# Mamba, mLSTM and graph-attention block over sixteen sequences in groups

A Trainium2 kernel in raw Bass, and a series of changes to it. Each change is traced through the code, then its result is given.

The kernel handles 16 sequences in eight groups of two, and PE, the scalar and vector engines and the sync queue walk the same static list `ORDER`, which interleaves weight preparation, the Mamba input and scan steps (`a`, `u`), the mLSTM (`x`) and the six-node attention graph (`f`) of different groups. PE writes matmuls into the PSUM banks `MA`, `MB`, `MY`, `FA` and the four banks of `heads`; the scalar and vector engines read them and work in SBUF, while the sync queue moves data. Ordering rests on counted semaphores: `after(eng, name, i, n)` waits until `name` has reached `i * PER[name] + n`, and a target of 0 or less emits no wait. In the scan, `weigh` fills `prd`, `add` sums four units per output chunk into `MY`, and `gather` on the vector engine reads that sum.

## The inputs

The reference program's inputs, by name, type and shape:

~~~text
x: float32 [16, 128, 256]
ctx_1024: float32 [16, 128, 256]
L0_attn_in_proj_w: float32 [1024, 256]
L0_attn_conv_w: float32 [512, 1, 4]
L0_attn_conv_b: float32 [512]
L0_attn_x_proj_w: float32 [96, 512]
L0_attn_dt_proj_w: float32 [512, 64]
L0_attn_dt_proj_b: float32 [512]
L0_attn_dt_ln_w: float32 [64]
L0_attn_b_ln_w: float32 [16]
L0_attn_c_ln_w: float32 [16]
L0_attn_A_log: float32 [512, 16]
L0_attn_D: float32 [512]
L0_attn_out_proj_w: float32 [256, 512]
L0_xattn_igate_kernel: float32 [768, 4]
L0_xattn_igate_bias: float32 [4]
L0_xattn_fgate_kernel: float32 [768, 4]
L0_xattn_fgate_bias: float32 [4]
L0_xattn_outnorm_scale: float32 [256]
L0_ffn_ew: float32 [6, 3]
L0_ffn_act_w: float32 [6]
L0_ffn_We: float32 [20, 256, 256]
L0_ffn_be: float32 [20, 256]
L0_ffn_Wq: float32 [6, 256, 256]
L0_ffn_Wk: float32 [6, 256, 256]
L0_ffn_Wv: float32 [6, 256, 256]
L0_ffn_Wo: float32 [6, 256, 256]
L0_ffn_ln_g: float32 [256]
L0_ffn_ln_b: float32 [256]
~~~

## The kernel

This version passes the check below. Parts that the changes do not touch are left out, as marked.

~~~python
from contextlib import ExitStack
import concourse.bass as bass
from concourse import mybir
F32 = mybir.dt.float32
BF16 = mybir.dt.bfloat16
ALU = mybir.AluOpType
ACT = mybir.ActivationFunctionType
AX = mybir.AxisListType
P = 128
B, L, H = 16, 128, 256
GB = 2
T = GB * L
NG = B // GB
HC = H // P
I = 2 * H
IC = I // P
NS = 16
R = 64
XH, XD = 4, 64
XP = XD + 1
NODES, EDGES = 6, 20
FH, FD = 8, 32
HPC = P // FD
BIG = 1e30
LN_EPS, RMS_EPS, HEAD_EPS, OUT_EPS = 1e-5, 1e-6, 1e-6, 1e-6
PAIRS = NS // 4
NPAIR = NS // 2
GF = 32
GROWS = GF + XH
UNITS = 2 * IC * PAIRS
PRDS = 5
STEPS = GB * HC
GRAPH = []
# ... lines 34 to 39 left out
F_STEPS = []
# ... lines 41 to 46 left out
        F_STEPS += [("f", "k", _c + 1)]
    F_STEPS += [("f", "node", _c)]
F_STEPS += [("f", "out", 0)]
FSLOTS = len(F_STEPS)
A_STEPS = [("a", "in", k) for k in range(11)]
U_STEPS = []
for _k in range(UNITS + 1):
    if _k == 0:
        U_STEPS += [("u", "bc", n) for n in range(PAIRS)]
    if _k < UNITS:
        U_STEPS += [("u", "unit", _k)]
    else:
        U_STEPS += [("u", "last", 0)]
    if UNITS // 2 - PAIRS <= _k < UNITS // 2:
        U_STEPS += [("u", "bc", _k - UNITS // 2 + 2 * PAIRS)]
    if _k % PAIRS == 2 and _k > PAIRS:
        U_STEPS += [("u", "gather", _k // PAIRS - 1)]
    if _k >= 2:
        U_STEPS += [("u", "add", _k - 2)]
U_STEPS += [("u", "add", UNITS - 1), ("u", "gather", 2 * IC - 1)]
X_STEPS = [("x", "ml", k) for k in range(5)]
for _h in range(XH):
    X_STEPS += [("x", "hs", _h), ("x", "hv", _h)]
X_STEPS += [("x", "norm", 0), ("x", "out", 0), ("x", "out", 1)]
P_STEPS = [("p", "prep", n) for n in range(3 * NODES)]
A_AT = [-50 + 3 * k for k in range(11)]
U_AT = [-18 + 62 * j // len(U_STEPS) for j in range(len(U_STEPS))]
X_AT = [43 + 23 * k // len(X_STEPS) for k in range(len(X_STEPS))]
P_AT = [-80 + 3 * k for k in range(len(P_STEPS))]
AT = (("a", A_STEPS, A_AT), ("u", U_STEPS, U_AT), ("x", X_STEPS, X_AT))
ORDER = [(FSLOTS * g + n, 0, g, n, step) for g in range(NG) for n, step in enumerate(F_STEPS)]
for _rank, (_name, _steps, _at) in enumerate(AT):
    ORDER += [(FSLOTS * (g - 1) + at, 1 + _rank, g, n, step)
              for g in range(NG) for n, (step, at) in enumerate(zip(_steps, _at))]
ORDER += [(at, 4, 0, n, step) for n, (step, at) in enumerate(zip(P_STEPS, P_AT))]
ORDER = [(step, g) for _, _, g, _, step in sorted(ORDER)]
V_CONVB, V_DTB, V_D, V_CONVW, V_ALOG = 0, 4, 8, 12, 28
V_NORM = V_ALOG + IC * NS
V_GBI = V_NORM + 1
V_BE = V_GBI + 1
V_EW = V_BE + EDGES * HC
V_ACTW = V_EW + NODES * 3
NV = V_ACTW + NODES
C_ID, C_MEAN, C_SEL, C_LO, C_CAUSAL = 0, P, 2 * P, 2 * P + 2 * NS, 2 * P + 2 * NS + 1
NC_ = C_CAUSAL + P
PER = dict(
    x_loaded=16, xr_loaded=16, c_loaded=32, out_stored=16, bc_stored=32,
    **{f"bs_in{q}": 32 for q in range(PAIRS)}, **{f"cs_in{q}": 32 for q in range(PAIRS)},
    ln1_rows=1, xnT_ps=1, xnT_ready=1,
    inproj_ps=4, inproj_read=4,
    tanh_u=1, tanh_g=1,
    conv_done=1, u_ready=1,
    xproj_ps=1, xsq=1, meansq_ps=1, rms_rstd=1, xdn_ready=1,
    dt_ps=2, dt_read=2, sp_tail=1, dt_ready=1, dtu_ready=1,
    decay=UNITS, inflow=UNITS, state=UNITS, outflow=UNITS, ysum=UNITS,
    y_read=8, y_ready=4,
    outproj_ps=1, x1_ready=1, ln_var2=1, ln_rstd2=1, ln2_rows=1,
    ctxT_ps=1, ctxT_ready=1, qT_ps=1, qT_ready=1,
    gate_ps=1, gate_read=1, gate_tail=1, gates_ready=1, gates_ps=1, gates_rows=1,
    sT_ps=XH, dT_ready=XH, cT_ready=XH, h_ps=XH, h_read=XH, em_ready=1,
    ln_var1=1, ln_rstd1=1, hvar=1, hrstd=1,
    x2_ready=1, ln_var3=1, ln_rstd3=1, ln3_rows=1, n0T_ps=1, n0T_ready=1,
    q_ps=NODES, k_ps=NODES, v_ps=NODES, q_read=NODES, k_read=NODES, v_ready=NODES,
    smax_ps=NODES, smax_read=NODES, maxT_ps=NODES, maxT_ready=NODES,
    score_ps=NODES, prob=NODES * STEPS, attn_ps=NODES * HC,
    den_inv=NODES * HC, attn_ready=NODES * HC, node_ps=NODES, node_ready=NODES,
    rows_ps=1, rows_read=1, ln_var4=1, ln_rstd4=1, out_ready=1,
    vec_a=16, vec_m=26, vec_f=6, act_a=4, act_m=5, act_f=2 * NODES + 1,
)
PRE = ["stats_seen", "in_loaded", "win_loaded", "const_loaded", "pool_consts", "pool_zeros", "vec_consts", "prep_ps", "prep_read",
       "prep_vec", "prep_bias_ps", "prep_bias", "w_loaded", "w_used", "setup_act"]
def build(nc, x, ctx_in, consts, vecs, rowvecs, w_in, w_x, w_dt, w_out, w_gate, w_edge, w_edgeT, w_node, out):
    bc_rows = nc.dram_tensor("bc_rows", (2, 2, NPAIR, 2, T), F32, kind="Internal").ap()
    with ExitStack() as es:
        def sb(name, shape, dt=F32):
            return es.enter_context(nc.sbuf_tensor(name, shape, dt))
        sig = {n: es.enter_context(nc.semaphore(n)) for n in [*PER, *PRE]}
        cst = sb("cst", [P, NC_])
        vec = sb("vec", [P, NV])
        rowv = sb("rowv", [P, 3, H])
        ident = cst[:, C_ID:C_ID + P]
        ident_bf = sb("ident_bf", [P, P], BF16)
        negsel_bf = sb("negsel_bf", [P, STEPS], BF16)
        strip = sb("strip", [P, STEPS])
        negid = sb("negid", [P, XH])
        causal = sb("causal", [P, P], BF16)
        ones = sb("ones", [P, L])
        win = sb("win", [P, HC, 2 * I])
# ... lines 135 to 186 left out
        SLOT = {-1: 0, 0: 1, 1: 2, 2: 3, 3: 4, 4: 2, 5: 4}
# ... lines 188 to 200 left out
        MA, MB, MY, FA = [es.enter_context(nc.psum_tensor(f"ps{j}", [P, 512], F32)) for j in range(4)]
        heads = es.enter_context(nc.psum_tensor("heads", [P, HPC, 512], F32))
        X0, X1, X2, X3 = [heads[:, j, :] for j in range(HPC)]
        AT_BANK = (FA[:], X0)
# ... lines 205 to 208 left out
        def after(eng, name, i, n):
            value = i * PER[name] + n
            if value > 0:
                eng.wait_ge(sig[name], value)
        def walk(steps):
            for (kind, name, n), group in ORDER:
                if kind + name in steps:
                    steps[kind + name](group, n)
        class Chain:
            def __init__(self, eng, name):
                self.eng, self.name, self.i, self.n = eng, name, 0, 0
            def start(self, i):
                self.i, self.n = i, 0
            def mark(self, ins):
                ins.then_inc(sig[self.name], 1)
                self.n += 1
                return self.n
            def wait(self, n):
                after(self.eng, self.name, self.i, n)
            def link(self, ins):
                self.wait(self.mark(ins))
            def end(self):
                assert self.n == PER[self.name], (self.name, self.n)
        @block.sync
        def _(sp):
            def load(dst, src, name):
                sp.dma_start(dst, src).then_inc(sig[name], 16)
            def load_x(i):
                after(sp, "ln1_rows", i - 1, 1)
                sp.dma_start(xin[:], x[bass.ds(i * GB, GB)].rearrange("b t h -> t b h")).then_inc(sig["x_loaded"], 16)
            def load_xr(i):
                after(sp, "out_ready", i - 2, 1)
                sp.dma_start(xr[i % 2][:], x[bass.ds(i * GB, GB)].rearrange("b t h -> t b h")
                             ).then_inc(sig["xr_loaded"], 16)
            def load_ctx(i):
                after(sp, "h_ps", i - 1, XH)
                if i == 0:
                    sp.wait_ge(sig["pool_consts"], 1)
                for b in range(GB):
                    sp.dma_start(vaug[:, b, :, 0:XD], ctx_in[i * GB + b].rearrange("t (h d) -> t h d", h=XH)
                                 ).then_inc(sig["c_loaded"], 16)
            def load_weights(c):
                g = GRAPH[c]
                if c >= 1:
                    sp.wait_ge(sig["w_used"], c)
                for n, src in (("eqT", w_edgeT[g["eq"]]), ("ekT", w_edgeT[g["ek"]]), ("evT", w_edgeT[g["ev"]]),
                               ("e", w_edge[g["eq"]]), ("q", w_node[0, c]), ("k", w_node[1, c]),
                               ("v", w_node[2, c]), ("o", w_node[3, c])):
                    sp.dma_start(stage[n], src).then_inc(sig["w_loaded"], 16)
            def prep(_, n):
                if n % 3 == 2 and n // 3 + 1 < NODES:
                    load_weights(n // 3 + 1)
            def mamba_in(i, step):
                if step == 2 and i + 1 < NG:
                    load_x(i + 1)
                if step == 9:
                    after(sp, "xdn_ready", i, 1)
                    after(sp, "outflow", i - 2, UNITS)
                    for j in range(2):
                        sp.dma_start(bc_rows[i % 2, j].rearrange("n a t -> (n a) t"),
                                     xdn[R + 32 * j:R + 32 * j + NS, :]).then_inc(sig["bc_stored"], 16)
# ... lines 270 to 280 left out
            def mlstm_out(i, step):
                if step == 0 and i + 1 < NG:
                    load_ctx(i + 1)
            def ffn_out(i, _):
                after(sp, "out_ready", i, 1)
                sp.dma_start(out[bass.ds(i * GB, GB)].rearrange("b t h -> t b h"), orow).then_inc(sig["out_stored"], 16)
                if i + 2 < NG:
                    load_xr(i + 2)
# ... lines 289 to 304 left out
        def _(pe):
            mm, tr = nc.tensor.matmul, nc.tensor.transpose
            def prep(_, n):
# ... lines 308 to 335 left out
                last.then_inc(sig["prep_bias_ps"], 1)
            def rows_to_T(bank, src):
                for a in range(HC):
                    for b in range(GB):
                        last = tr(bank[:, a * T + b * L:a * T + (b + 1) * L], src[:, b, a * P:(a + 1) * P], ident)
                return last
            def mamba_in(i, step):
                if step == 1:
                    after(pe, "ln1_rows", i, 1)
                    after(pe, "dt_read", i - 1, 2)
                    rows_to_T(MA, rows).then_inc(sig["xnT_ps"], 1)
                if step in (2, 3, 4, 5):
                    j = step - 2
                    if j == 0:
                        after(pe, "xnT_ready", i, 1)
                    else:
                        after(pe, "inproj_read", i, j)
                    for a in range(2):
                        m = 2 * j + a
                        for k in range(HC):
                            last = mm(MA[:, a * T:(a + 1) * T], win[:, k, m * P:(m + 1) * P], xnT[:, k, :],
                                      start=(k == 0), stop=(k == HC - 1))
                    last.then_inc(sig["inproj_ps"], 1)
                if step == 7:
                    if i == 0:
                        pe.wait_ge(sig["const_loaded"], 16 * 5)
                    after(pe, "inproj_read", i, 4)
                    after(pe, "u_ready", i, 1)
                    for k in range(IC):
                        last = mm(MA[:, 0:T], wx[:, k, :], u[i % 2][:, k, :], start=(k == 0), stop=(k == IC - 1))
                    last.then_inc(sig["xproj_ps"], 1)
                if step == 8:
                    after(pe, "xsq", i, 1)
                    mm(MA[:, T:2 * T], cst[:, C_MEAN:C_MEAN + P], xsq, start=True,
                       stop=True).then_inc(sig["meansq_ps"], 1)
                if step == 9:
                    after(pe, "xdn_ready", i, 1)
                    for j in range(2):
                        if j:
                            after(pe, "dt_read", i, 1)
                        for a in range(2):
                            m = 2 * j + a
                            last = mm(MA[:, a * T:(a + 1) * T], wdt[:, m * P:(m + 1) * P], xdn[0:R, :],
                                      start=True, stop=True)
                        last.then_inc(sig["dt_ps"], 1)
            def add(i, k):
                m, q = k // PAIRS, k % PAIRS
                if q == 0:
                    after(pe, "y_read", i, m)
                after(pe, "outflow", i, k + 1)
                for a in range(2):
                    last = mm(MY[:, 0:T], ident, prd[(i * UNITS + k) % PRDS][:, a, :],
                              start=(q == 0 and a == 0), stop=(q == PAIRS - 1 and a == 1))
                last.then_inc(sig["ysum"], 1)
            def mlstm(i, step):
                if step == 0:
                    after(pe, "c_loaded", i, 32)
                    after(pe, "n0T_ready", i - 1, 1)
                    for h in range(XH):
                        r0, at = h % 2 * XD, h // 2 * T
                        for b in range(GB):
                            last = mm(MB[r0:r0 + XD, at + b * L:at + (b + 1) * L], vaug[:, b, h, 0:XD], ident,
                                      start=True, stop=True, tile_position=(0, r0))
                    last.then_inc(sig["ctxT_ps"], 1)
                if step == 1:
                    after(pe, "ctxT_ready", i, 1)
                    after(pe, "y_ready", i, 4)
                    for b in range(GB):
                        for k in range(IC):
                            last = mm(MB[:, b * H:(b + 1) * H], gate[i % 2][:, k, b * L:(b + 1) * L], wout[:, k, :],
                                      start=(k == 0), stop=(k == IC - 1))
                    last.then_inc(sig["outproj_ps"], 1)
                if step == 2:
                    after(pe, "ln2_rows", i, 1)
                    rows_to_T(MB, mrow).then_inc(sig["qT_ps"], 1)
                if step == 3:
                    after(pe, "qT_ready", i, 1)
                    for k in range(3 * HC):
                        src = mqT if k < HC else ctxT
                        last = mm(MB[0:GROWS, 0:T], wgate[:, k, :], src[:, k % HC, :],
                                  start=(k == 0), stop=(k == 3 * HC - 1))
                    last.then_inc(sig["gate_ps"], 1)
                if step == 4:
                    after(pe, "gates_ready", i, 1)
                    for j, src in enumerate((grow, gtop)):
                        for b in range(GB):
                            last = tr(MB[:, (j * GB + b) * XH:(j * GB + b + 1) * XH], src[:, b * L:(b + 1) * L],
                                      cst[0:XH, C_ID:C_ID + XH])
                    last.then_inc(sig["gates_ps"], 1)
            def head_scores(i, h):
                hp, rs = h // 2, slice(h % 2 * XD, (h % 2 + 1) * XD)
                if h == 0:
                    after(pe, "gates_rows", i, 1)
                else:
                    after(pe, "h_read", i, h)
                mm(MB[:, 0:T], negid[0:XH, h:h + 1].broadcast_to([XH, P]), gmax, start=True, stop=False)
                mm(MB[:, 0:T], ident_bf[:], causal[:].unsqueeze(1).broadcast_to([P, GB, L]), start=False, stop=True)
                for b in range(GB):
                    last = mm(MB[:, T + b * L:T + (b + 1) * L], ctxT[rs, hp, b * L:(b + 1) * L],
                              mqT[rs, hp, b * L:(b + 1) * L], start=True, stop=True, tile_position=(h % 2 * XD, 0))
                last.then_inc(sig["sT_ps"], 1)
            def head_values(i, h):
                after(pe, "cT_ready", i, h + 1)
                for b in range(GB):
                    last = mm(MB[:, b * XP:(b + 1) * XP], cT[:, h % 2, b, :], vaug[:, b, h, :], start=True, stop=True)
                last.then_inc(sig["h_ps"], 1)
            def mlstm_out(i, step):
                if step == 0:
                    return
                after(pe, "ln3_rows", i, 1)
                rows_to_T(MB, mrow).then_inc(sig["n0T_ps"], 1)
            def project(bank, w, src, done):
                for a in range(HC):
                    for k in range(HC):
                        last = mm(bank[:, a * T:(a + 1) * T], w[:, k, a * P:(a + 1) * P], src[:, k, :],
                                  start=(k == 0), stop=(k == HC - 1))
                last.then_inc(sig[done], 1)
            def keys(i, c):
                if c == 0:
                    after(pe, "n0T_ready", i, 1)
                project(X2, wk_f[c], node[SLOT[GRAPH[c]["k"]]], "k_ps")
            def queries(i, c):
                if c >= 1:
                    after(pe, "node_ready", i, c)
                project(FA, wq_f[c], node[SLOT[GRAPH[c]["q"]]], "q_ps")
            def values(i, c):
                if i == 0 and c == 0:
                    pe.wait_ge(sig["prep_bias"], 2 * NODES)
                for b in range(GB):
                    for k in range(HC):
                        last = mm(X3[:, b * H:(b + 1) * H], node[SLOT[GRAPH[c]["v"]]][:, k, b * L:(b + 1) * L],
                                  wv_f[c][:, k, :], start=(k == 0), stop=(k == HC - 1))
                last.then_inc(sig["v_ps"], 1)
            def strips(s):
                m, b = s // GB, s % GB
                for h in range(HPC):
                    rs = slice(FD * h, FD * (h + 1))
                    yield h, rs, (rs, m, slice(b * L, (b + 1) * L)), slice(s * L, (s + 1) * L)
# ... lines 474 to 483 left out
            def node_score(i, c):
                after(pe, "smax_read", i, c + 1)
                tr(FA[:, 0:P], mx[:], ident).then_inc(sig["maxT_ps"], 1)
                for s in range(STEPS):
                    for h, rs, at, to in strips(s):
# ... lines 489 to 509 left out
            def node_edge(i, c):
                src = node[SLOT[GRAPH[c]["q"]]]
                for a in range(HC):
                    for k in range(HC):
                        mm(X1[:, a * T:(a + 1) * T], we_f[c][:, k, a * P:(a + 1) * P], src[:, k, :],
                           start=(a == 0 and k == 0), stop=False, skip_group_check=True)
            def node_out(i, c):
                for k in range(HC):
                    after(pe, "attn_ready", i, c * HC + k + 1)
                    for a in range(HC):
                        last = mm(X1[:, a * T:(a + 1) * T], wo_f[c][:, k, a * P:(a + 1) * P], aT[:, k, :],
                                  start=False, stop=(k == HC - 1), skip_group_check=True)
                last.then_inc(sig["node_ps"], 1)
            def ffn_out(i, _):
                after(pe, "node_ready", i, NODES)
                for b in range(GB):
                    for a in range(HC):
                        last = tr(X1[:, b * H + a * P:b * H + (a + 1) * P],
                                  node[SLOT[NODES - 1]][:, a, b * L:(b + 1) * L], ident)
                last.then_inc(sig["rows_ps"], 1)
            pe.wait_ge(sig["in_loaded"], 16 * 2)
# ... lines 531 to 533 left out
            pe.wait_ge(sig["pool_zeros"], 1)
            walk(dict(pprep=prep, ain=mamba_in, uadd=add, xml=mlstm, xhs=head_scores, xhv=head_values, xout=mlstm_out,
                      fk=keys, fq=queries, fv=values, fmax=node_max, fscore=node_score, fattend=node_attend,
                      fedge=node_edge, fnode=node_out, fout=ffn_out))
        @block.scalar
        def _(act):
            fn = nc.scalar.activation
            a_chain, m_chain, f_chain = Chain(act, "act_a"), Chain(act, "act_m"), Chain(act, "act_f")
            def rstd_of(chain, var_sig, done_sig, i, dst):
                after(act, var_sig, i, 1)
                chain.link(fn(dst, dst, ACT.Ln))
                fn(dst, dst, ACT.Exp, scale=-0.5).then_inc(sig[done_sig], 1)
            def prep(_, n):
                c, part = n // 3, n % 3
                if part:
                    return
                for j, (w, e) in enumerate(((wq_f, 0), (wk_f, 1), (wv_f, 2))):
                    act.wait_ge(sig["prep_ps"], 3 * c + j + 1)
                    bank = (X0, X1, X2)[j]
                    fn(w[c][:].rearrange("p a b -> p (a b)"), bank, ACT.Copy,
                       scale=vec[:, V_EW + 3 * c + e:V_EW + 3 * c + e + 1]).then_inc(sig["prep_read"], 1)
            def mamba_in(i, step):
                p = i % 2
                if step == 0:
                    a_chain.start(i)
                    rstd_of(a_chain, "ln_var1", "ln_rstd1", i, rstd[:])
                if step == 1:
                    after(act, "xnT_ps", i, 1)
                    after(act, "dt_ready", i - 1, 1)
                    fn(xnT.rearrange("p a b -> p (a b)"), MA[:], ACT.Copy).then_inc(sig["xnT_ready"], 1)
                if step in (2, 3):
                    j = step - 2
                    after(act, "state", i - 2, UNITS)
                    after(act, "inproj_ps", i, j + 1)
                    for a in range(2):
                        last = fn(hs_pad[p][:, 2 * j + a, :, 1:L + 1],
                                  MA[:, a * T:(a + 1) * T].rearrange("p (b t) -> p b t", b=GB), ACT.Copy)
                    last.then_inc(sig["inproj_read"], 1)
                if step in (4, 5):
                    j = step - 2
                    after(act, "outproj_ps", i - 2, 1)
                    after(act, "inproj_ps", i, j + 1)
                    fn(gate[p][:, 2 * j - 4:2 * j - 2, :].rearrange("p a b -> p (a b)"), MA[:], ACT.Copy,
                       scale=0.5).then_inc(sig["inproj_read"], 1)
                if step == 5:
                    after(act, "inproj_read", i, 4)
                    fn(dt[p][:], gate[p][:], ACT.Tanh).then_inc(sig["tanh_g"], 1)
                    after(act, "conv_done", i, 1)
                    fn(th[:], u[p][:], ACT.Tanh).then_inc(sig["tanh_u"], 1)
                    act.preload_act_table_set("natural_log_exp_and_others")
                if step == 7:
                    after(act, "xproj_ps", i, 1)
                    after(act, "u_ready", i, 1)
                    fn(xsq, MA[:, 0:T], ACT.Square).then_inc(sig["xsq"], 1)
                if step == 8:
                    after(act, "meansq_ps", i, 1)
                    a_chain.link(fn(xrs, MA[:, T:2 * T], ACT.Ln, bias=RMS_EPS))
                    fn(xrs, xrs, ACT.Exp, scale=-0.5).then_inc(sig["rms_rstd"], 1)
                if step == 9:
                    after(act, "xdn_ready", i, 1)
                    for c in range(IC):
                        if c % 2 == 0:
                            after(act, "dt_ps", i, c // 2 + 1)
                        last = fn(dt[p][:, c, :], MA[:, (c % 2) * T:(c % 2 + 1) * T], ACT.Identity,
                                  bias=vec[:, V_DTB + c:V_DTB + c + 1])
                        if c % 2:
                            last.then_inc(sig["dt_read"], 1)
                    after(act, "dt_read", i, 2)
                    a_chain.link(fn(th[:], dt[p][:], ACT.Abs))
                    a_chain.link(fn(th[:], th[:], ACT.Exp, scale=-1.0))
                    fn(th[:], th[:], ACT.Ln, bias=1.0).then_inc(sig["sp_tail"], 1)
                    a_chain.end()
            def unit(i, k):
                hf, c, q = k // (UNITS // 2), k // PAIRS % IC, k % PAIRS
                if k == 0:
                    after(act, "dt_ready", i, 1)
                after(act, "state", i, k - 1)
                for a in range(2):
# ... lines 612 to 616 left out
            def mlstm(i, step):
                if step == 0:
                    m_chain.start(i)
                    after(act, "ctxT_ps", i, 1)
                    fn(ctxT[:].rearrange("p a b -> p (a b)"), MB[:], ACT.Copy).then_inc(sig["ctxT_ready"], 1)
                if step == 1:
                    rstd_of(m_chain, "ln_var2", "ln_rstd2", i, mrstd[:])
                if step == 2:
                    after(act, "qT_ps", i, 1)
                    fn(mqT.rearrange("p a b -> p (a b)"), MB[:], ACT.Copy).then_inc(sig["qT_ready"], 1)
                if step == 3:
                    after(act, "gate_ps", i, 1)
                    fn(grow, MB[0:XH, 0:T], ACT.Identity, bias=vec[0:XH, V_GBI:V_GBI + 1])
                    fn(gfm, MB[GF:GROWS, 0:T], ACT.Identity, bias=vec[GF:GROWS, V_GBI:V_GBI + 1]).then_inc(sig["gate_read"], 1)
                    after(act, "gate_read", i, 1)
                    m_chain.link(fn(gfa, gfm, ACT.Abs))
                    m_chain.link(fn(gfa, gfa, ACT.Exp, scale=-1.0))
                    fn(gfa, gfa, ACT.Ln, bias=1.0).then_inc(sig["gate_tail"], 1)
                if step == 4:
                    after(act, "gates_ps", i, 1)
                    fn(rm[:].rearrange("p a b -> p (a b)"), MB[:, 0:2 * GB * XH], ACT.Copy).then_inc(sig["gates_rows"], 1)
                    after(act, "gates_rows", i, 1)
                    fn(em[:], rm[:, 1, :], ACT.Exp, scale=-1.0).then_inc(sig["em_ready"], 1)
            def head_scores(i, h):
                after(act, "sT_ps", i, h + 1)
                after(act, "cT_ready", i, h - 1)
                for b in range(GB):
                    last = fn(dT[:, h % 2, b, :], MB[:, b * L:(b + 1) * L], ACT.Exp,
                              bias=rm[:, 0, b * XH + h:b * XH + h + 1])
                last.then_inc(sig["dT_ready"], 1)
            def head_norm(i, _):
                rstd_of(m_chain, "hvar", "hrstd", i, hva[:])
            def mlstm_out(i, step):
                if step == 0:
                    rstd_of(m_chain, "ln_var3", "ln_rstd3", i, mrstd[:])
                    return
                after(act, "n0T_ps", i, 1)
                after(act, "k_ps", i - 1, NODES - 1)
                fn(node[0][:].rearrange("p a b -> p (a b)"), MB[:], ACT.Copy).then_inc(sig["n0T_ready"], 1)
                m_chain.end()
            def queries(i, c):
                after(act, "q_ps", i, c + 1)
                for a in range(HC):
                    last = fn(qT[:, a, :], FA[:, a * T:(a + 1) * T], ACT.Identity, bias=fb[:, c, a:a + 1])
                last.then_inc(sig["q_read"], 1)
            def values(i, c):
                after(act, "v_ps", i, c + 1)
                fn(vrow[:].rearrange("p a b -> p (a b)"), X3, ACT.Copy).then_inc(sig["v_ready"], 1)
            def keys(i, c):
                after(act, "k_ps", i, c + 1)
                for a in range(HC):
                    last = fn(kT[:, a, :], X2[:, a * T:(a + 1) * T], ACT.Identity, bias=fb[:, c, 2 + a:3 + a])
                last.then_inc(sig["k_read"], 1)
            def node_score(i, c):
                if c == 0:
                    f_chain.start(i)
                after(act, "maxT_ps", i, c + 1)
                fn(mxT[:], FA[:, 0:P], ACT.Copy).then_inc(sig["maxT_ready"], 1)
                after(act, "score_ps", i, c + 1)
                for s in range(STEPS):
                    fn(pr[s][:], heads[:, :, s * L:(s + 1) * L], ACT.Exp, scale=FD ** -0.5).then_inc(sig["prob"], 1)
            def node_attend(i, cs_):
                c, s = cs_ // STEPS, cs_ % STEPS
                m, b = s // GB, s % GB
                if b == GB - 1:
                    if c == 0 and m == 0:
                        after(act, "out_stored", i - 1, 16)
                    after(act, "attn_ps", i, c * HC + m + 1)
                    f_chain.link(fn(dinv[:, m, :], AT_BANK[m][:, T:2 * T], ACT.Ln))
                    fn(dinv[:, m, :], dinv[:, m, :], ACT.Exp, scale=-1.0).then_inc(sig["den_inv"], 1)
            def node_out(i, c):
                after(act, "node_ps", i, c + 1)
                for a in range(HC):
                    last = fn(node[SLOT[c]][:, a, :], X1[:, a * T:(a + 1) * T], ACT.Identity,
                              bias=fb[:, c, 6 + a:7 + a])
                last.then_inc(sig["node_ready"], 1)
            def ffn_out(i, _):
                rstd_of(f_chain, "ln_var4", "ln_rstd4", i, frstd[:])
                f_chain.end()
# ... lines 696 to 705 left out
        def _(dve):
            v = nc.vector
            a_chain, m_chain, f_chain = Chain(dve, "vec_a"), Chain(dve, "vec_m"), Chain(dve, "vec_f")
            def col(n):
                return vec[:, n:n + 1]
            def setup():
                dve.wait_ge(sig["in_loaded"], 16 * 2)
                v.tensor_copy(ident_bf[:], ident)
                v.tensor_reduce(strip[:], ident.rearrange("p (h s) -> p s h", h=HPC)[:, 0:STEPS, :], AX.X,
                                ALU.add).then_inc(sig["vec_consts"], 1)
                v.tensor_scalar(negid[:], cst[:, C_ID:C_ID + XH], -1.0, None, ALU.mult)
                v.tensor_copy(causal[:], cst[:, C_CAUSAL:C_CAUSAL + P])
# ... lines 718 to 725 left out
            def prep(_, n):
# ... lines 727 to 740 left out
                if part == 2:
                    dve.wait_ge(sig["prep_bias_ps"], 2 * c + 2)
                    dve.wait_ge(sig["prep_vec"], c + 1)
                    v.scalar_tensor_tensor(fb[:, c, 6:8], X3[:, 8:10], col(V_ACTW + c), bias_t[:], ALU.mult,
                                           ALU.add).then_inc(sig["prep_bias"], 1)
                    dve.wait_ge(sig["prep_bias"], 2 * c + 2)
                    dve.sem_inc(sig["w_used"], 1)
            def layer_norm(i, chain, n, src, mean_var, stats, inv, eps, dst):
                for b in range(GB):
                    m = chain.mark(v.bn_stats(stats[:, b, :], src(b)))
# ... lines 751 to 754 left out
                chain.wait(m)
                v.tensor_scalar(inv[:], mean_var[:, :, 1], eps, None, ALU.add).then_inc(sig[f"ln_var{n}"], 1)
                after(dve, f"ln_rstd{n}", i, 1)
                for b in range(GB):
# ... lines 759 to 761 left out
            def mamba_in(i, step):
# ... lines 763 to 782 left out
                if step == 6:
                    after(dve, "tanh_g", i, 1)
                    v.scalar_tensor_tensor(gate[p][:], dt[p][:], 1.0, gate[p][:], ALU.add, ALU.mult)
                    after(dve, "tanh_u", i, 1)
                    v.scalar_tensor_tensor(u[p][:], th[:], 1.0, u[p][:], ALU.add, ALU.mult).then_inc(sig["u_ready"], 1)
                if step == 8:
                    after(dve, "rms_rstd", i, 1)
                    after(dve, "bc_stored", i - 1, 32)
                    v.scalar_tensor_tensor(xdn[:], MA[:, 0:T], col(V_NORM), xrs, ALU.mult,
                                           ALU.mult).then_inc(sig["xdn_ready"], 1)
                if step == 10:
                    after(dve, "sp_tail", i, 1)
                    v.scalar_tensor_tensor(dt[p][:], dt[p][:], 0.0, th[:], ALU.max, ALU.add).then_inc(sig["dt_ready"], 1)
                    after(dve, "dt_ready", i, 1)
                    v.tensor_tensor(dtu[p], dt[p][:].rearrange("p c (b t) -> p c b t", b=GB),
                                    u[p][:].rearrange("p c (b t) -> p c b t", b=GB), ALU.mult).then_inc(sig["dtu_ready"], 1)
                    a_chain.end()
            def feed(i, k):
                hf, c, q = k // (UNITS // 2), k // PAIRS % IC, k % PAIRS
                after(dve, f"bs_in{q}", i, 16 * (hf + 1))
                if k == 0:
                    after(dve, "dtu_ready", i, 1)
                after(dve, "state", i, k - 1)
                v.tensor_tensor(inf[k % 2][:].rearrange("p a (b t) -> p a b t", b=GB),
                                dtu[i % 2][:, c:c + 1, :, :].broadcast_to([P, 2, GB, L]),
                                bs[:, q].rearrange("p a (b t) -> p a b t", b=GB), ALU.mult).then_inc(sig["inflow"], 1)
            def scan(i, k):
                after(dve, "decay", i, k + 1)
                after(dve, "inflow", i, k + 1)
                after(dve, "outflow", i, k - 1)
                v.tensor_tensor_scan(hst[k % 2][:].rearrange("p a b -> p (a b)"),
                                     dec[k % 2][:].rearrange("p a b t -> p (a b t)"),
                                     inf[k % 2][:].rearrange("p a b -> p (a b)"), 0.0, ALU.mult,
                                     ALU.add).then_inc(sig["state"], 1)
            def weigh(i, k):
                hf, q = k // (UNITS // 2), k % PAIRS
                after(dve, "state", i, k + 1)
                after(dve, "ysum", i, k - PRDS + 1)
                after(dve, f"cs_in{q}", i, 16 * (hf + 1))
                v.tensor_tensor(prd[(i * UNITS + k) % PRDS][:], hst[k % 2][:], cs[:, q],
                                ALU.mult).then_inc(sig["outflow"], 1)
            def gather(i, m):
                hf, c = m // IC, m % IC
                uc = u[i % 2][:, c, :]
                after(dve, "ysum", i, (m + 1) * PAIRS)
                if m >= IC:
                    after(dve, "y_read", i, c + 1)
                src = MY[:, 0:T]
                if hf == 0:
                    v.scalar_tensor_tensor(uc, uc, col(V_D + c), src, ALU.mult, ALU.add).then_inc(sig["y_read"], 1)
                else:
                    v.tensor_tensor(uc, uc, src, ALU.add).then_inc(sig["y_read"], 1)
                    after(dve, "y_read", i, m + 1)
                    v.tensor_tensor(gate[i % 2][:, c, :], gate[i % 2][:, c, :], uc, ALU.mult).then_inc(sig["y_ready"], 1)
            def unit(i, k):
                if k == 0:
                    feed(i, 0)
                if k + 1 < UNITS:
                    feed(i, k + 1)
                if k >= 1:
                    weigh(i, k - 1)
                scan(i, k)
            def unit_last(i, _):
                weigh(i, UNITS - 1)
            def mlstm(i, step):
                if step == 1:
                    m_chain.start(i)
                    after(dve, "xr_loaded", i, 16)
                    after(dve, "outproj_ps", i, 1)
                    xi = xr[i % 2]
                    v.tensor_tensor(xi[:].rearrange("p a b -> p (a b)"), xi[:].rearrange("p a b -> p (a b)"), MB[:],
                                    ALU.add).then_inc(sig["x1_ready"], 1)
                    after(dve, "x1_ready", i, 1)
                    layer_norm(i, m_chain, 2, lambda b: xi[:, b, :], mmv, mbn, mrstd, LN_EPS, mrow).then_inc(sig["ln2_rows"], 1)
                if step == 3:
                    after(dve, "gate_tail", i, 1)
                    m_chain.link(v.scalar_tensor_tensor(gfm, gfm, 0.0, gfa, ALU.min, ALU.subtract))
                    for b in range(GB):
                        m = m_chain.mark(v.tensor_tensor_scan(gcum[:, b * L:(b + 1) * L], ones[0:XH, 0:L],
                                                              gfm[:, b * L:(b + 1) * L], 0.0, ALU.mult, ALU.add))
                    m_chain.wait(m)
                    m_chain.link(v.tensor_tensor(grow, grow, gcum, ALU.subtract))
                    for b in range(GB):
                        m = m_chain.mark(v.tensor_tensor_scan(gmax[:, b * L:(b + 1) * L], grow[:, b * L:(b + 1) * L],
                                                              grow[:, b * L:(b + 1) * L], -BIG, ALU.max, ALU.max))
                    m_chain.wait(m)
                    v.tensor_tensor(gtop, gcum, gmax, ALU.add).then_inc(sig["gates_ready"], 1)
            def head_scores(i, h):
                after(dve, "sT_ps", i, h + 1)
                after(dve, "dT_ready", i, h + 1)
                after(dve, "h_ps", i, h - 1)
                v.scalar_tensor_tensor(cT[:, h % 2].rearrange("p b t -> p (b t)"), MB[:, T:2 * T], XD ** -0.5,
                                       dT[:, h % 2].rearrange("p b t -> p (b t)"), ALU.mult,
                                       ALU.mult).then_inc(sig["cT_ready"], 1)
            def head_values(i, h):
                after(dve, "h_ps", i, h + 1)
                v.tensor_copy(hrow[:, :, h, :], MB[:, 0:GB * XP].rearrange("p (b d) -> p b d", b=GB)
                              ).then_inc(sig["h_read"], 1)
            def head_norm(i, _):
                if i == 0:
# ... lines 883 to 895 left out
                m_chain.link(v.tensor_reduce(hva[:], hsq, AX.X, ALU.add))
                v.tensor_scalar(hva[:], hva[:], 1.0 / XD, HEAD_EPS, ALU.mult, ALU.add).then_inc(sig["hvar"], 1)
                after(dve, "hrstd", i, 1)
                m_chain.link(v.tensor_tensor(hn, hn, hva[:].unsqueeze(2).broadcast_to(wide), ALU.mult))
# ... lines 900 to 902 left out
            def mlstm_out(i, step):
                if step == 1:
                    return
                xi = xr[i % 2]
                heads_of = xi[:].rearrange("p b (h d) -> p b h d", h=XH)
                v.tensor_tensor(heads_of, heads_of, hrow[:, :, :, 0:XD], ALU.add).then_inc(sig["x2_ready"], 1)
                after(dve, "x2_ready", i, 1)
                layer_norm(i, m_chain, 3, lambda b: xi[:, b, :], mmv, mbn, mrstd, LN_EPS, mrow).then_inc(sig["ln3_rows"], 1)
                m_chain.end()
            def node_max(i, c):
                after(dve, "smax_ps", i, c + 1)
                v.tensor_reduce(mx[:].rearrange("p (h s) -> p h s", h=HPC)[:, :, 0:STEPS],
                                heads[:].rearrange("p h (s k) -> p h s k", s=STEPS), AX.X, ALU.max
                                ).then_inc(sig["smax_read"], 1)
            def node_attend(i, cs_):
                c, s = cs_ // STEPS, cs_ % STEPS
                m, b = s // GB, s % GB
                if b == GB - 1:
                    after(dve, "den_inv", i, c * HC + m + 1)
                    v.tensor_tensor(aT[:, m, :], AT_BANK[m][:, 0:T], dinv[:, m, :], ALU.mult).then_inc(sig["attn_ready"], 1)
            def ffn_out(i, _):
# ... lines 924 to 929 left out
                f_chain.link(v.tensor_tensor(orow, orow, rowv[:, 2:3, :].broadcast_to([P, GB, H]), ALU.add))
                v.tensor_tensor(orow, orow, xr[i % 2][:], ALU.add).then_inc(sig["out_ready"], 1)
                f_chain.end()
            setup()
# ... lines 934 to 938 left out
        def _(pool):
            g = nc.gpsimd
            g.memset(ones[:], 1.0)
            for j in range(2):
                g.memset(hs_pad[j][:].rearrange("p a b t -> p (a b t)"), 0.0)
            for j in range(2):
                g.memset(dec[j][:].rearrange("p a b t -> p (a b t)"), 0.0)
            g.memset(vaug[:].rearrange("p b h d -> p (b h d)"), 1.0).then_inc(sig["pool_consts"], 1)
            g.memset(mx[:], 0.0).then_inc(sig["pool_zeros"], 1)
def kernel(**inputs):
# ... lines 949 to 952 left out
    def chunks(w):
        return np.ascontiguousarray(w.reshape(-1, P, w.shape[-1]).transpose(1, 0, 2))
    def cols(w):
        return w.reshape(w.shape[0] // P, P, -1).transpose(1, 0, 2).reshape(P, -1)
# ... lines 957 to 981 left out
    def many(w):
        return np.ascontiguousarray(np.swapaxes(w.reshape(*w.shape[:-2], HC, P, H), -3, -2))
# ... lines 984 to 991 left out
    args = {n: nc.dram_tensor(f"in_{n}", w.shape, mybir.dt.from_np(w.dtype), kind="ExternalInput").ap()
            for n, w in arrays.items()}
    out = nc.dram_tensor("out_dram", (B, L, H), F32, kind="ExternalOutput").ap()
# ... lines 995 to 998 left out
~~~

## The check

Each version is built for the chip and then run in the instruction-level simulator with its race detector on. The run must end, and the outputs must be finite and agree with the reference within bounds. A version can fail by a data race (a PSUM bank conflict among them), a semaphore race, a deadlock, NaN or inf, wrong values, a read of memory that it has not written, or a refusal by the build. The simulator fills memory that was never written with NaN and refuses most reads of bytes that still belong to an earlier tile.

## Change 1, to the kernel above

This one passes the check and is taken as given; a later change starts from it.

~~~diff
--- before.py
+++ after.py
@@ -103,7 +103,7 @@
     outproj_ps=1, x1_ready=1, ln_var2=1, ln_rstd2=1, ln2_rows=1,
     ctxT_ps=1, ctxT_ready=1, qT_ps=1, qT_ready=1,
     gate_ps=1, gate_read=1, gate_tail=1, gates_ready=1, gates_ps=1, gates_rows=1,
-    sT_ps=XH, dT_ready=XH, cT_ready=XH, h_ps=XH, h_read=XH, em_ready=1,
+    dbc_ps=XH, sT_ps=XH, dT_ready=XH, cT_ready=XH, h_ps=XH, h_read=XH, em_ready=1,
     ln_var1=1, ln_rstd1=1, hvar=1, hrstd=1,
     x2_ready=1, ln_var3=1, ln_rstd3=1, ln3_rows=1, n0T_ps=1, n0T_ready=1,
     q_ps=NODES, k_ps=NODES, v_ps=NODES, q_read=NODES, k_read=NODES, v_ready=NODES,
~~~

## Change 2, on top of change 1

~~~diff
--- before.py
+++ after.py
@@ -59,10 +59,10 @@
         U_STEPS += [("u", "last", 0)]
     if UNITS // 2 - PAIRS <= _k < UNITS // 2:
         U_STEPS += [("u", "bc", _k - UNITS // 2 + 2 * PAIRS)]
+    if _k >= 2:
+        U_STEPS += [("u", "add", _k - 2)]
     if _k % PAIRS == 2 and _k > PAIRS:
         U_STEPS += [("u", "gather", _k // PAIRS - 1)]
-    if _k >= 2:
-        U_STEPS += [("u", "add", _k - 2)]
 U_STEPS += [("u", "add", UNITS - 1), ("u", "gather", 2 * IC - 1)]
 X_STEPS = [("x", "ml", k) for k in range(5)]
 for _h in range(XH):
@@ -381,10 +381,10 @@
             def add(i, k):
                 m, q = k // PAIRS, k % PAIRS
                 if q == 0:
-                    after(pe, "y_read", i, m)
+                    after(pe, "y_read", i, m - 1)
                 after(pe, "outflow", i, k + 1)
                 for a in range(2):
-                    last = mm(MY[:, 0:T], ident, prd[(i * UNITS + k) % PRDS][:, a, :],
+                    last = mm(MY[:, m % 2 * T:(m % 2 + 1) * T], ident, prd[(i * UNITS + k) % PRDS][:, a, :],
                               start=(q == 0 and a == 0), stop=(q == PAIRS - 1 and a == 1))
                 last.then_inc(sig["ysum"], 1)
             def mlstm(i, step):
@@ -429,7 +429,8 @@
                 else:
                     after(pe, "h_read", i, h)
                 mm(MB[:, 0:T], negid[0:XH, h:h + 1].broadcast_to([XH, P]), gmax, start=True, stop=False)
-                mm(MB[:, 0:T], ident_bf[:], causal[:].unsqueeze(1).broadcast_to([P, GB, L]), start=False, stop=True)
+                mm(MB[:, 0:T], ident_bf[:], causal[:].unsqueeze(1).broadcast_to([P, GB, L]), start=False,
+                   stop=True).then_inc(sig["dbc_ps"], 1)
                 for b in range(GB):
                     last = mm(MB[:, T + b * L:T + (b + 1) * L], ctxT[rs, hp, b * L:(b + 1) * L],
                               mqT[rs, hp, b * L:(b + 1) * L], start=True, stop=True, tile_position=(h % 2 * XD, 0))
@@ -638,7 +639,7 @@
                     after(act, "gates_rows", i, 1)
                     fn(em[:], rm[:, 1, :], ACT.Exp, scale=-1.0).then_inc(sig["em_ready"], 1)
             def head_scores(i, h):
-                after(act, "sT_ps", i, h + 1)
+                after(act, "dbc_ps", i, h + 1)
                 after(act, "cT_ready", i, h - 1)
                 for b in range(GB):
                     last = fn(dT[:, h % 2, b, :], MB[:, b * L:(b + 1) * L], ACT.Exp,
@@ -827,7 +828,7 @@
                 after(dve, "ysum", i, (m + 1) * PAIRS)
                 if m >= IC:
                     after(dve, "y_read", i, c + 1)
-                src = MY[:, 0:T]
+                src = MY[:, m % 2 * T:(m % 2 + 1) * T]
                 if hf == 0:
                     v.scalar_tensor_tensor(uc, uc, col(V_D + c), src, ALU.mult, ALU.add).then_inc(sig["y_read"], 1)
                 else:
~~~

The change alternates `add` and `gather` between halves of `MY`, loosens the `y_read` wait, reorders their steps, and starts the scalar engine's `head_scores` on `dbc_ps`. Two things are to be checked: whether ACT's read of `MB[:, 0:T]` stays apart from PE's score matmuls into that bank, and whether `gather`'s read of `MY` stays apart from PE's writes to its other half.

In `head_scores`, PE's `causal` matmul into `MB[:, 0:T]` now raises `dbc_ps`, and PE's next matmuls write columns 256 to 511 of `MB`. `MB` is `[P, 512]` F32, 2 KiB per partition: one bank. ACT waits for `dbc_ps` and for an earlier head's `cT_ready`, then reads the first half, so nothing separates it from those matmuls. This fault is met later: `head_scores` needs `gates_rows`, which lies behind `outproj_ps`, and that matmul waits for four `y_ready` from gathers 4 to 7.

`MY` is also one bank. In group 0, `add` k = 4 has m = 1 and q = 0; its `y_read` target is 0, so no wait is emitted. Its `outflow` >= 5 comes from `weigh(4)` in unit 5. DVE reaches `gather` m = 0 after unit 6 and waits for `ysum` >= 4, which adds 0 to 3 supply.

So nothing orders the matmuls of adds 4 and 5 into columns 256 to 511 against DVE's read of columns 0 to 255. The Trainium skill, "PSUM — Partial Sum Buffer", states that two engines on one bank and quadrant collide even at disjoint columns.

Verdict: it fails with a data race.

Result: the version failed with a data race.

~~~text
PsumBankConflict: PSUM bank conflict (core 0): DVE READ(ps2) and the earlier PE WRITE(ps2) both use PSUM bank 2, partitions 0-31, and nothing orders them: the earlier instruction is PE instruction #69 and engine DVE is only synchronized with PE instructions through #65. Two engines may not access one 2048-byte PSUM bank within the same 32-partition quadrant at the same time, reads included and whether or not their bytes overlap (here partitions 0-127 on PE and 0-127 on DVE): the bank is one single-ported RAM per partition and the hardware does not arbitrate. On trn2 the NEFF runs to completion and NRT reports TRAINIUM_NC_ERROR_TYPE_PSUM_COLLISION (NRT_EXEC_COMPLETED_WITH_ERR, code 1004), a colliding read can return corrupted data and a colliding Activation or DVE write is mostly dropped; measured for every pairing of a PE write, an Activation read or write and a DVE read or write in one block, clean across quadrants and across banks. Order the two with a semaphore wait, or put them on different banks. (neuron-cc's scheduler fences such pairs, in a pass concourse does not run; Tile serializes the accesses to each PSUM bank.)
[cut]
~~~

## Change 3, to the kernel above

This one passes the check and is taken as given; later changes start from it.

~~~diff
--- before.py
+++ after.py
@@ -69,10 +69,13 @@
     X_STEPS += [("x", "hs", _h), ("x", "hv", _h)]
 X_STEPS += [("x", "norm", 0), ("x", "out", 0), ("x", "out", 1)]
 P_STEPS = [("p", "prep", n) for n in range(3 * NODES)]
-A_AT = [-50 + 3 * k for k in range(11)]
-U_AT = [-18 + 62 * j // len(U_STEPS) for j in range(len(U_STEPS))]
-X_AT = [43 + 23 * k // len(X_STEPS) for k in range(len(X_STEPS))]
-P_AT = [-80 + 3 * k for k in range(len(P_STEPS))]
+A_AT = [-91, -89, -78, -76, -64, -59, -58, -53, -46, -43, -35]
+U_AT = [-43, -40, -37, -37, -32, -31, -31, -29, -29, -26, -26, -24, -24, -23, -23, -23, -20, -20, -19, -18, -15,
+        -14, -13, -13, -12, -9, -9, -8, -4, -3, -2, -2, -2, -1, -1, 0, 0, 3, 3, 3, 4, 7, 10, 11, 11, 11, 12, 14,
+        14, 14, 14, 15, 16, 17, 19, 20, 22, 22, 22, 22, 22, 22, 23, 23, 24, 25, 25, 25, 25, 26, 26, 29, 31, 31,
+        33, 33, 35, 35, 36, 36, 36]
+X_AT = [5, 37, 42, 44, 47, 47, 48, 49, 52, 52, 53, 54, 55, 56, 60, 65]
+P_AT = [-885, -882, -651, -544, -458, -352, -186, -154, -143, -124, -103, -97, -88, -87, -75, -28, -25, -16]
 AT = (("a", A_STEPS, A_AT), ("u", U_STEPS, U_AT), ("x", X_STEPS, X_AT))
 ORDER = [(FSLOTS * g + n, 0, g, n, step) for g in range(NG) for n, step in enumerate(F_STEPS)]
 for _rank, (_name, _steps, _at) in enumerate(AT):
@@ -559,8 +562,7 @@
                     rstd_of(a_chain, "ln_var1", "ln_rstd1", i, rstd[:])
                 if step == 1:
                     after(act, "xnT_ps", i, 1)
-                    after(act, "dt_ready", i - 1, 1)
-                    fn(xnT.rearrange("p a b -> p (a b)"), MA[:], ACT.Copy).then_inc(sig["xnT_ready"], 1)
+                    fn(xnT[:].rearrange("p a b -> p (a b)"), MA[:], ACT.Copy).then_inc(sig["xnT_ready"], 1)
                 if step in (2, 3):
                     j = step - 2
                     after(act, "state", i - 2, UNITS)
@@ -579,18 +581,18 @@
                     after(act, "inproj_read", i, 4)
                     fn(dt[p][:], gate[p][:], ACT.Tanh).then_inc(sig["tanh_g"], 1)
                     after(act, "conv_done", i, 1)
+                    after(act, "dt_ready", i - 1, 1)
                     fn(th[:], u[p][:], ACT.Tanh).then_inc(sig["tanh_u"], 1)
                     act.preload_act_table_set("natural_log_exp_and_others")
                 if step == 7:
                     after(act, "xproj_ps", i, 1)
-                    after(act, "u_ready", i, 1)
                     fn(xsq, MA[:, 0:T], ACT.Square).then_inc(sig["xsq"], 1)
                 if step == 8:
                     after(act, "meansq_ps", i, 1)
                     a_chain.link(fn(xrs, MA[:, T:2 * T], ACT.Ln, bias=RMS_EPS))
                     fn(xrs, xrs, ACT.Exp, scale=-0.5).then_inc(sig["rms_rstd"], 1)
                 if step == 9:
-                    after(act, "xdn_ready", i, 1)
+                    after(act, "u_ready", i, 1)
                     for c in range(IC):
                         if c % 2 == 0:
                             after(act, "dt_ps", i, c // 2 + 1)
~~~

## Change 4, on top of change 3

~~~diff
--- before.py
+++ after.py
@@ -59,10 +59,10 @@
         U_STEPS += [("u", "last", 0)]
     if UNITS // 2 - PAIRS <= _k < UNITS // 2:
         U_STEPS += [("u", "bc", _k - UNITS // 2 + 2 * PAIRS)]
+    if _k >= 2:
+        U_STEPS += [("u", "add", _k - 2)]
     if _k % PAIRS == 2 and _k > PAIRS:
         U_STEPS += [("u", "gather", _k // PAIRS - 1)]
-    if _k >= 2:
-        U_STEPS += [("u", "add", _k - 2)]
 U_STEPS += [("u", "add", UNITS - 1), ("u", "gather", 2 * IC - 1)]
 X_STEPS = [("x", "ml", k) for k in range(5)]
 for _h in range(XH):
@@ -106,7 +106,7 @@
     outproj_ps=1, x1_ready=1, ln_var2=1, ln_rstd2=1, ln2_rows=1,
     ctxT_ps=1, ctxT_ready=1, qT_ps=1, qT_ready=1,
     gate_ps=1, gate_read=1, gate_tail=1, gates_ready=1, gates_ps=1, gates_rows=1,
-    sT_ps=XH, dT_ready=XH, cT_ready=XH, h_ps=XH, h_read=XH, em_ready=1,
+    dbc_ps=XH, sT_ps=XH, dT_ready=XH, cT_ready=XH, h_ps=XH, h_read=XH, em_ready=1,
     ln_var1=1, ln_rstd1=1, hvar=1, hrstd=1,
     x2_ready=1, ln_var3=1, ln_rstd3=1, ln3_rows=1, n0T_ps=1, n0T_ready=1,
     q_ps=NODES, k_ps=NODES, v_ps=NODES, q_read=NODES, k_read=NODES, v_ready=NODES,
@@ -384,10 +384,10 @@
             def add(i, k):
                 m, q = k // PAIRS, k % PAIRS
                 if q == 0:
-                    after(pe, "y_read", i, m)
+                    after(pe, "y_read", i, m - 1)
                 after(pe, "outflow", i, k + 1)
                 for a in range(2):
-                    last = mm(MY[:, 0:T], ident, prd[(i * UNITS + k) % PRDS][:, a, :],
+                    last = mm(MY[:, m % 2 * T:(m % 2 + 1) * T], ident, prd[(i * UNITS + k) % PRDS][:, a, :],
                               start=(q == 0 and a == 0), stop=(q == PAIRS - 1 and a == 1))
                 last.then_inc(sig["ysum"], 1)
             def mlstm(i, step):
@@ -562,7 +562,8 @@
                     rstd_of(a_chain, "ln_var1", "ln_rstd1", i, rstd[:])
                 if step == 1:
                     after(act, "xnT_ps", i, 1)
-                    fn(xnT[:].rearrange("p a b -> p (a b)"), MA[:], ACT.Copy).then_inc(sig["xnT_ready"], 1)
+                    after(act, "dt_ready", i - 1, 1)
+                    fn(xnT.rearrange("p a b -> p (a b)"), MA[:], ACT.Copy).then_inc(sig["xnT_ready"], 1)
                 if step in (2, 3):
                     j = step - 2
                     after(act, "state", i - 2, UNITS)
@@ -581,18 +582,18 @@
                     after(act, "inproj_read", i, 4)
                     fn(dt[p][:], gate[p][:], ACT.Tanh).then_inc(sig["tanh_g"], 1)
                     after(act, "conv_done", i, 1)
-                    after(act, "dt_ready", i - 1, 1)
                     fn(th[:], u[p][:], ACT.Tanh).then_inc(sig["tanh_u"], 1)
                     act.preload_act_table_set("natural_log_exp_and_others")
                 if step == 7:
                     after(act, "xproj_ps", i, 1)
+                    after(act, "u_ready", i, 1)
                     fn(xsq, MA[:, 0:T], ACT.Square).then_inc(sig["xsq"], 1)
                 if step == 8:
                     after(act, "meansq_ps", i, 1)
                     a_chain.link(fn(xrs, MA[:, T:2 * T], ACT.Ln, bias=RMS_EPS))
                     fn(xrs, xrs, ACT.Exp, scale=-0.5).then_inc(sig["rms_rstd"], 1)
                 if step == 9:
-                    after(act, "u_ready", i, 1)
+                    after(act, "xdn_ready", i, 1)
                     for c in range(IC):
                         if c % 2 == 0:
                             after(act, "dt_ps", i, c // 2 + 1)
~~~

The change alternates `add` alone between halves of `MY`, loosens the `y_read` wait, reorders the `add` and `gather` steps, declares `dbc_ps`, and rearranges the scalar engine's `mamba_in` waits. Two things are to be checked: whether PE never writes one half of bank `MY` while `gather` reads the other, and whether `y_read` at `m - 1` protects each half until its previous sum is read, across groups too.

`MY` is `[P, 512]` F32, 2 KiB per partition, so both halves of 256 columns lie in one bank. In group 0, `add` k = 4 has m = 1 and q = 0: `after(pe, "y_read", i, m - 1)` has target 0 and emits nothing. Its other wait, `outflow` >= 5, is met by `weigh(4)` inside DVE's unit 5. DVE runs `gather` m = 0 after unit 6, waiting for `ysum` >= 4, which adds 0 to 3 supply. Nothing orders PE's writes of add 4 to columns 256 to 511 against that read of `MY[:, 0:T]`. The Trainium skill, "PSUM — Partial Sum Buffer", says such accesses collide at disjoint columns too, and a colliding read mostly gets wrong data.

The `y_read` target for sum m counts gathers through m - 2; for m = 0 it is 8i - 1, gathers 0 to 6 of the previous group. That would guard bytes in alternating halves, not the shared bank. `gather` also keeps `src = MY[:, 0:T]`, so for odd m it reads the half its sum is not in. This second fault starts at gather 1, behind gather 0 in DVE's order.

Verdict: it fails with a data race.

Result: the version failed with a data race.

~~~text
PsumBankConflict: PSUM bank conflict (core 0): DVE READ(ps2) and the earlier PE WRITE(ps2) both use PSUM bank 2, partitions 0-31, and nothing orders them: the earlier instruction is PE instruction #151 and engine DVE is only synchronized with PE instructions through #149. Two engines may not access one 2048-byte PSUM bank within the same 32-partition quadrant at the same time, reads included and whether or not their bytes overlap (here partitions 0-127 on PE and 0-127 on DVE): the bank is one single-ported RAM per partition and the hardware does not arbitrate. On trn2 the NEFF runs to completion and NRT reports TRAINIUM_NC_ERROR_TYPE_PSUM_COLLISION (NRT_EXEC_COMPLETED_WITH_ERR, code 1004), a colliding read can return corrupted data and a colliding Activation or DVE write is mostly dropped; measured for every pairing of a PE write, an Activation read or write and a DVE read or write in one block, clean across quadrants and across banks. Order the two with a semaphore wait, or put them on different banks. (neuron-cc's scheduler fences such pairs, in a pass concourse does not run; Tile serializes the accesses to each PSUM bank.)
[cut]
~~~

## Change 5, on top of change 3

~~~diff
--- before.py
+++ after.py
@@ -384,10 +384,10 @@
             def add(i, k):
                 m, q = k // PAIRS, k % PAIRS
                 if q == 0:
-                    after(pe, "y_read", i, m)
+                    after(pe, "y_read", i, m - 1)
                 after(pe, "outflow", i, k + 1)
                 for a in range(2):
-                    last = mm(MY[:, 0:T], ident, prd[(i * UNITS + k) % PRDS][:, a, :],
+                    last = mm(MY[:, m % 2 * T:(m % 2 + 1) * T], ident, prd[(i * UNITS + k) % PRDS][:, a, :],
                               start=(q == 0 and a == 0), stop=(q == PAIRS - 1 and a == 1))
                 last.then_inc(sig["ysum"], 1)
             def mlstm(i, step):
@@ -562,7 +562,8 @@
                     rstd_of(a_chain, "ln_var1", "ln_rstd1", i, rstd[:])
                 if step == 1:
                     after(act, "xnT_ps", i, 1)
-                    fn(xnT[:].rearrange("p a b -> p (a b)"), MA[:], ACT.Copy).then_inc(sig["xnT_ready"], 1)
+                    after(act, "dt_ready", i - 1, 1)
+                    fn(xnT.rearrange("p a b -> p (a b)"), MA[:], ACT.Copy).then_inc(sig["xnT_ready"], 1)
                 if step in (2, 3):
                     j = step - 2
                     after(act, "state", i - 2, UNITS)
@@ -581,18 +582,18 @@
                     after(act, "inproj_read", i, 4)
                     fn(dt[p][:], gate[p][:], ACT.Tanh).then_inc(sig["tanh_g"], 1)
                     after(act, "conv_done", i, 1)
-                    after(act, "dt_ready", i - 1, 1)
                     fn(th[:], u[p][:], ACT.Tanh).then_inc(sig["tanh_u"], 1)
                     act.preload_act_table_set("natural_log_exp_and_others")
                 if step == 7:
                     after(act, "xproj_ps", i, 1)
+                    after(act, "u_ready", i, 1)
                     fn(xsq, MA[:, 0:T], ACT.Square).then_inc(sig["xsq"], 1)
                 if step == 8:
                     after(act, "meansq_ps", i, 1)
                     a_chain.link(fn(xrs, MA[:, T:2 * T], ACT.Ln, bias=RMS_EPS))
                     fn(xrs, xrs, ACT.Exp, scale=-0.5).then_inc(sig["rms_rstd"], 1)
                 if step == 9:
-                    after(act, "u_ready", i, 1)
+                    after(act, "xdn_ready", i, 1)
                     for c in range(IC):
                         if c % 2 == 0:
                             after(act, "dt_ps", i, c // 2 + 1)
~~~

The change alternates `add` alone between halves of `MY`, lowers the `y_read` count by one, and rearranges the scalar engine's waits in `mamba_in`. Two things are to be checked: whether PE's matmuls into one half of `MY` never coincide with `gather`'s read of the same bank, and whether ACT's writes to `xnT`, `th` and `dt[p]` stay ordered after the vector engine's reads.

`add` now writes `MY[:, m % 2 * T:(m % 2 + 1) * T]`, and with T = 256 both halves share the 2 KiB of one bank. The step list puts `gather` m = 0 ahead of `add` k = 4, but the first runs on DVE and the second on PE, so the list orders nothing between them. Add 4 has m = 1; its `y_read` target in group 0 is 0, so only `outflow` >= 5 holds it. `weigh(4)` in unit 5 raises that, and DVE issues gather 0 after unit 6. Gather 0 waits for `ysum` >= 4, adds 0 to 3 only. PE's write to columns 256 to 511 is thus unordered with DVE's read of columns 0 to 255. By the Trainium skill, "PSUM — Partial Sum Buffer", one bank and quadrant collides whatever the columns.

ACT waits for `dt_ready` of group i - 1 before `xnT`, hence before the later `th` writes, and for `u_ready` in step 7, before step 9 rewrites `dt[p]` and `th`. Those hold. `gather` still reads `src = MY[:, 0:T]` for odd m, a second fault that begins only at gather 1.

Verdict: it fails with a data race.

Result: the version failed with a data race.

~~~text
PsumBankConflict: PSUM bank conflict (core 0): PE WRITE(ps2) and the earlier DVE READ(ps2) both use PSUM bank 2, partitions 0-31, and nothing orders them: the earlier instruction is DVE instruction #93 and engine PE is only synchronized with DVE instructions through #88. Two engines may not access one 2048-byte PSUM bank within the same 32-partition quadrant at the same time, reads included and whether or not their bytes overlap (here partitions 0-127 on DVE and 0-127 on PE): the bank is one single-ported RAM per partition and the hardware does not arbitrate. On trn2 the NEFF runs to completion and NRT reports TRAINIUM_NC_ERROR_TYPE_PSUM_COLLISION (NRT_EXEC_COMPLETED_WITH_ERR, code 1004), a colliding read can return corrupted data and a colliding Activation or DVE write is mostly dropped; measured for every pairing of a PE write, an Activation read or write and a DVE read or write in one block, clean across quadrants and across banks. Order the two with a semaphore wait, or put them on different banks. (neuron-cc's scheduler fences such pairs, in a pass concourse does not run; Tile serializes the accesses to each PSUM bank.)
[cut]
~~~

## Change 6, on top of change 3

~~~diff
--- before.py
+++ after.py
@@ -562,7 +562,8 @@
                     rstd_of(a_chain, "ln_var1", "ln_rstd1", i, rstd[:])
                 if step == 1:
                     after(act, "xnT_ps", i, 1)
-                    fn(xnT[:].rearrange("p a b -> p (a b)"), MA[:], ACT.Copy).then_inc(sig["xnT_ready"], 1)
+                    after(act, "dt_ready", i - 1, 1)
+                    fn(xnT.rearrange("p a b -> p (a b)"), MA[:], ACT.Copy).then_inc(sig["xnT_ready"], 1)
                 if step in (2, 3):
                     j = step - 2
                     after(act, "state", i - 2, UNITS)
@@ -581,18 +582,18 @@
                     after(act, "inproj_read", i, 4)
                     fn(dt[p][:], gate[p][:], ACT.Tanh).then_inc(sig["tanh_g"], 1)
                     after(act, "conv_done", i, 1)
-                    after(act, "dt_ready", i - 1, 1)
                     fn(th[:], u[p][:], ACT.Tanh).then_inc(sig["tanh_u"], 1)
                     act.preload_act_table_set("natural_log_exp_and_others")
                 if step == 7:
                     after(act, "xproj_ps", i, 1)
+                    after(act, "u_ready", i, 1)
                     fn(xsq, MA[:, 0:T], ACT.Square).then_inc(sig["xsq"], 1)
                 if step == 8:
                     after(act, "meansq_ps", i, 1)
                     a_chain.link(fn(xrs, MA[:, T:2 * T], ACT.Ln, bias=RMS_EPS))
                     fn(xrs, xrs, ACT.Exp, scale=-0.5).then_inc(sig["rms_rstd"], 1)
                 if step == 9:
-                    after(act, "u_ready", i, 1)
+                    after(act, "xdn_ready", i, 1)
                     for c in range(IC):
                         if c % 2 == 0:
                             after(act, "dt_ps", i, c // 2 + 1)
~~~

The change moves the scalar engine's `dt_ready` wait in `mamba_in` back to the `xnT` copy, adds a `u_ready` wait before `xsq`, and waits on `xdn_ready` before the `dt[p]` writes. Two things are to be checked: whether `dt[p]` and `th` are overwritten only after their vector-engine reads, and whether the earlier `dt_ready` wait can always be met under the listed `A_AT` positions.

In the printed lines DVE reads `th` by that name twice per group: step 6 marks `u_ready`, step 10 marks `dt_ready`. ACT waits for `dt_ready` of group i - 1 in step 1, ahead of step 5's Tanh into `th`, and for `u_ready` in step 7, ahead of step 9's `ACT.Abs` into `th`. For `dt[p]`, step 5 follows `after(act, "state", i - 2, UNITS)`; those scans lie behind `dtu_ready` of the buffer's previous group. Step 9's rewrite follows `u_ready`, and the vector queue is strict FIFO, so the `gate[p]` instruction that read `dt[p]` stands ahead of it. Both buffers are overwritten only after these readers.

Step 10 of group i - 1 sits at -35 in its own frame. With seven handlers over 6 nodes, 24 `attend` steps and `out`, `FSLOTS` is 67, so in group i's frame that is -102, before step 1 at -89 in the one `ORDER` that PE, ACT, DVE and the sync queue walk. DVE's step 10 needs `sp_tail` from ACT's step 9, at -110. For i = 0 the target is 0 and no wait is emitted. The other waits also look back: step 6 (-58) before step 7 (-53), step 8 (-46) before step 9 (-43).

Verdict: it passes the check.

Result: the version passed the check.
